# Reordering of the token-mixer output accumulation in PSUM (residual product before attention product) and of the output phase's spill loads

A Trainium2 kernel in raw Bass, reviewed for correctness before it was run.

## The reference

~~~python
import numpy as np
import jax
import jax.numpy as jnp
def _softmax(x, axis=-1):
    return jax.nn.softmax(x, axis=axis)
def _gelu(x):
    return jax.nn.gelu(x, approximate=True)
def _silu(x):
    return jax.nn.silu(x)
def _sigmoid(x):
    return jax.nn.sigmoid(x)
def _layernorm(x, axis=-1, eps=1e-05):
    m = jnp.mean(x, axis=axis, keepdims=True)
    v = jnp.var(x, axis=axis, keepdims=True)
    return (x - m) / jnp.sqrt(v + eps)
def _scatter_add(tgt, idx, src, axis=0):
    return tgt.at[idx].add(src)
def _segment_sum(src, seg, n):
    return jax.ops.segment_sum(src, seg, n)
kernel_name = 'mk_early_fusion_d1_tok_img1024_r4_0a5bd6'
def setup_inputs(seed: int=0):
    np.random.seed(seed)
    _w = jnp.asarray
    def _rec_inputs():
        import jax
        import jax.numpy as jnp
        _rk = jax.random.key(seed)
        x = 7.22013e-05 + 1.00017 * jax.random.normal(jax.random.fold_in(_rk, 1), (32, 64, 256, 4), jnp.float32)
        txt = -1.32754e-10 + 0.999995 * jax.random.normal(jax.random.fold_in(_rk, 2), (32, 128, 256), jnp.float32)
        return (x, txt)
    x, txt = _rec_inputs()
    def _L0_tok_setup():
        import jax, jax.numpy as jnp
        import numpy as np
        B, F, L, H, D = (8, 64, 256, 4, 64)
        MODEL = H * F
        WIN = 128
        def _local_mask():
            m = np.ones((L, L), dtype=bool)
            m = np.tril(m, WIN - 1)
            m = np.triu(m, -(WIN - 1))
            return jnp.asarray(m)
        def _flatten(y):
            n = y.shape[0]
            return y.transpose(0, 2, 3, 1).reshape(n, L, -1)
        key = jax.random.key(seed)
        ks = jax.random.split(key, 12)
        s = lambda n: 1.0 / np.sqrt(n)
        xav = np.sqrt(6.0 / (L + L))
        return {'x': jax.random.normal(ks[0], (B, F, L, H), jnp.float32), 'Wq_w': jax.random.normal(ks[1], (D, F), jnp.float32) * s(F), 'Wq_b': jnp.zeros((D,), jnp.float32), 'Wk_w': jax.random.normal(ks[2], (D, F), jnp.float32) * s(F), 'Wk_b': jnp.zeros((D,), jnp.float32), 'Wv_w': jax.random.normal(ks[3], (D, F), jnp.float32) * s(F), 'Wv_b': jnp.zeros((D,), jnp.float32), 'w_bias': jax.random.uniform(ks[4], (L, L), jnp.float32, -xav, xav), 'out_w': jax.random.normal(ks[5], (H * D, MODEL), jnp.float32) * s(H * D), 'out_b': jnp.zeros((MODEL,), jnp.float32), 'ln_g': jnp.ones((MODEL,), jnp.float32), 'ln_b': jnp.zeros((MODEL,), jnp.float32), 'local_mask': _local_mask()}
    _L0_tok_all = _L0_tok_setup()
    _L0_tok_in = {k: v for k, v in _L0_tok_all.items() if k in ('Wq_w', 'Wq_b', 'Wk_w', 'Wk_b', 'Wv_w', 'Wv_b', 'w_bias', 'out_w', 'out_b', 'ln_g', 'ln_b', 'local_mask')}
    del _L0_tok_all
    def _L0_attn_setup():
        import jax, jax.numpy as jnp
        import numpy as np
        EMBED_DIM = 256
        NUM_HEADS = 16
        HEAD_DIM = EMBED_DIM // NUM_HEADS
        NUM_LANDMARKS = 64
        REG = 1e-06
        BATCH = 2
        SEQ = 2048
        def _sq_dists(X, L):
            Xn = jnp.sum(X * X, axis=-1, keepdims=True)
            Ln = jnp.sum(L * L, axis=-1, keepdims=True)
            XL = jnp.einsum('bhnd,bhkd->bhnk', X, L)
            return jnp.maximum(Xn + jnp.swapaxes(Ln, -2, -1) - 2.0 * XL, 0.0)
        key = jax.random.key(seed)
        ks = jax.random.split(key, 10)
        s = 0.02
        inp = {'query': jax.random.normal(ks[0], (BATCH, SEQ, EMBED_DIM), dtype=jnp.float32), 'Wq': jax.random.normal(ks[1], (EMBED_DIM, EMBED_DIM), dtype=jnp.float32) * s, 'bq': jnp.zeros((EMBED_DIM,), jnp.float32), 'Wk': jax.random.normal(ks[2], (EMBED_DIM, EMBED_DIM), dtype=jnp.float32) * s, 'bk': jnp.zeros((EMBED_DIM,), jnp.float32), 'Wv': jax.random.normal(ks[3], (EMBED_DIM, EMBED_DIM), dtype=jnp.float32) * s, 'bv': jnp.zeros((EMBED_DIM,), jnp.float32), 'Wo': jax.random.normal(ks[4], (EMBED_DIM, EMBED_DIM), dtype=jnp.float32) * s, 'bo': jnp.zeros((EMBED_DIM,), jnp.float32), 'temperature': jnp.asarray(float(HEAD_DIM), jnp.float32), 'landmark_idx': jnp.arange(NUM_LANDMARKS, dtype=jnp.int32) * (SEQ // NUM_LANDMARKS)}
        return inp
    _L0_attn_all = _L0_attn_setup()
    _L0_attn_in = {k: v for k, v in _L0_attn_all.items() if k in ('Wq', 'bq', 'Wk', 'bk', 'Wv', 'bv', 'Wo', 'bo', 'temperature', 'landmark_idx')}
    del _L0_attn_all
    def _L0_ffn_setup():
        import jax, jax.numpy as jnp
        import numpy as np
        B, S, D, H = (8, 256, 256, 1024)
        E, R = (3, 8)
        SCALING = 1.0 / R
        def _mole(x, W, b, A, Bm, Rw):
            gates = jax.nn.softmax(jnp.einsum('bsd,de->bse', x, Rw), axis=-1)
            base = jnp.einsum('bsd,dh->bsh', x, W) + b
            z = jnp.einsum('bsd,edr->ebsr', x, A)
            zg = z * jnp.transpose(gates, (2, 0, 1))[..., None]
            lora = jnp.einsum('ebsr,erh->bsh', zg, Bm)
            return base + SCALING * lora
        key = jax.random.key(seed)
        ks = jax.random.split(key, 12)
        s = lambda k, shape, scale: jax.random.normal(k, shape, dtype=jnp.float32) * scale
        return {'x': s(ks[0], (B, S, D), 1.0), 'W1': s(ks[1], (D, H), D ** (-0.5)), 'b1': jnp.zeros((H,), jnp.float32), 'A1': s(ks[2], (E, D, R), D ** (-0.5)), 'B1': s(ks[3], (E, R, H), 0.0) + s(ks[4], (E, R, H), R ** (-0.5)), 'R1': s(ks[5], (D, E), D ** (-0.5)), 'W2': s(ks[6], (H, D), H ** (-0.5)), 'b2': jnp.zeros((D,), jnp.float32), 'A2': s(ks[7], (E, H, R), H ** (-0.5)), 'B2': s(ks[8], (E, R, D), R ** (-0.5)), 'R2': s(ks[9], (H, E), H ** (-0.5))}
    _L0_ffn_all = _L0_ffn_setup()
    _L0_ffn_in = {k: v for k, v in _L0_ffn_all.items() if k in ('W1', 'b1', 'A1', 'B1', 'R1', 'W2', 'b2', 'A2', 'B2', 'R2')}
    del _L0_ffn_all
    return {'x': x, 'txt': txt, 'L0_tok_Wq_w': _L0_tok_in['Wq_w'], 'L0_tok_Wq_b': _L0_tok_in['Wq_b'], 'L0_tok_Wk_w': _L0_tok_in['Wk_w'], 'L0_tok_Wk_b': _L0_tok_in['Wk_b'], 'L0_tok_Wv_w': _L0_tok_in['Wv_w'], 'L0_tok_Wv_b': _L0_tok_in['Wv_b'], 'L0_tok_w_bias': _L0_tok_in['w_bias'], 'L0_tok_out_w': _L0_tok_in['out_w'], 'L0_tok_out_b': _L0_tok_in['out_b'], 'L0_tok_ln_g': _L0_tok_in['ln_g'], 'L0_tok_ln_b': _L0_tok_in['ln_b'], 'L0_tok_local_mask': _L0_tok_in['local_mask'], 'L0_attn_Wq': _L0_attn_in['Wq'], 'L0_attn_bq': _L0_attn_in['bq'], 'L0_attn_Wk': _L0_attn_in['Wk'], 'L0_attn_bk': _L0_attn_in['bk'], 'L0_attn_Wv': _L0_attn_in['Wv'], 'L0_attn_bv': _L0_attn_in['bv'], 'L0_attn_Wo': _L0_attn_in['Wo'], 'L0_attn_bo': _L0_attn_in['bo'], 'L0_attn_temperature': _L0_attn_in['temperature'], 'L0_attn_landmark_idx': _L0_attn_in['landmark_idx'], 'L0_ffn_W1': _L0_ffn_in['W1'], 'L0_ffn_b1': _L0_ffn_in['b1'], 'L0_ffn_A1': _L0_ffn_in['A1'], 'L0_ffn_B1': _L0_ffn_in['B1'], 'L0_ffn_R1': _L0_ffn_in['R1'], 'L0_ffn_W2': _L0_ffn_in['W2'], 'L0_ffn_b2': _L0_ffn_in['b2'], 'L0_ffn_A2': _L0_ffn_in['A2'], 'L0_ffn_B2': _L0_ffn_in['B2'], 'L0_ffn_R2': _L0_ffn_in['R2']}
def reference(x, txt, L0_tok_Wq_w, L0_tok_Wq_b, L0_tok_Wk_w, L0_tok_Wk_b, L0_tok_Wv_w, L0_tok_Wv_b, L0_tok_w_bias, L0_tok_out_w, L0_tok_out_b, L0_tok_ln_g, L0_tok_ln_b, L0_tok_local_mask, L0_attn_Wq, L0_attn_bq, L0_attn_Wk, L0_attn_bk, L0_attn_Wv, L0_attn_bv, L0_attn_Wo, L0_attn_bo, L0_attn_temperature, L0_attn_landmark_idx, L0_ffn_W1, L0_ffn_b1, L0_ffn_A1, L0_ffn_B1, L0_ffn_R1, L0_ffn_W2, L0_ffn_b2, L0_ffn_A2, L0_ffn_B2, L0_ffn_R2):
    import jax
    import jax.numpy as jnp
    def _L0_tok_ref(x, Wq_w, Wq_b, Wk_w, Wk_b, Wv_w, Wv_b, w_bias, out_w, out_b, ln_g, ln_b, local_mask):
        import jax, jax.numpy as jnp
        import numpy as np
        B, F, L, H, D = (8, 64, 256, 4, 64)
        MODEL = H * F
        WIN = 128
        def _local_mask():
            m = np.ones((L, L), dtype=bool)
            m = np.tril(m, WIN - 1)
            m = np.triu(m, -(WIN - 1))
            return jnp.asarray(m)
        def _flatten(y):
            n = y.shape[0]
            return y.transpose(0, 2, 3, 1).reshape(n, L, -1)
        def proj(w, b):
            y = jnp.einsum('nclh,dc->ndlh', x, w) + b[None, :, None, None]
            return _flatten(y)
        q = proj(Wq_w, Wq_b)
        k = proj(Wk_w, Wk_b)
        v = proj(Wv_w, Wv_b)
        wb = w_bias * local_mask.astype(w_bias.dtype)
        ew = jnp.exp(wb)
        ek = jnp.exp(k)
        num = jnp.einsum('ts,nsd->ntd', ew, ek * v)
        den = jnp.einsum('ts,nsd->ntd', ew, ek)
        y = jax.nn.sigmoid(q) * num / den
        h = y @ out_w + out_b + _flatten(x)
        mu = jnp.mean(h, axis=-1, keepdims=True)
        var = jnp.mean(jnp.square(h - mu), axis=-1, keepdims=True)
        return (h - mu) * jax.lax.rsqrt(var + 1e-05) * ln_g + ln_b
    def _L0_attn_ref(query, Wq, bq, Wk, bk, Wv, bv, Wo, bo, temperature, landmark_idx):
        import jax, jax.numpy as jnp
        import numpy as np
        EMBED_DIM = 256
        NUM_HEADS = 16
        HEAD_DIM = EMBED_DIM // NUM_HEADS
        NUM_LANDMARKS = 64
        REG = 1e-06
        BATCH = 2
        SEQ = 2048
        def _sq_dists(X, L):
            Xn = jnp.sum(X * X, axis=-1, keepdims=True)
            Ln = jnp.sum(L * L, axis=-1, keepdims=True)
            XL = jnp.einsum('bhnd,bhkd->bhnk', X, L)
            return jnp.maximum(Xn + jnp.swapaxes(Ln, -2, -1) - 2.0 * XL, 0.0)
        b, n, _ = query.shape
        Q = (query @ Wq.T + bq).reshape(b, n, NUM_HEADS, HEAD_DIM).transpose(0, 2, 1, 3)
        K = (query @ Wk.T + bk).reshape(b, n, NUM_HEADS, HEAD_DIM).transpose(0, 2, 1, 3)
        V = (query @ Wv.T + bv).reshape(b, n, NUM_HEADS, HEAD_DIM).transpose(0, 2, 1, 3)
        landmarks = K[:, :, landmark_idx, :]
        C_Q = _sq_dists(Q, landmarks)
        C_K = _sq_dists(K, landmarks)
        W_sq = C_K[:, :, landmark_idx, :]
        Phi_Q = jnp.exp(-C_Q / temperature)
        Phi_K = jnp.exp(-C_K / temperature)
        W_kernel = jnp.exp(-W_sq / temperature) + REG * jnp.eye(NUM_LANDMARKS, dtype=query.dtype)
        Z = jnp.einsum('bhnk,bhnd->bhkd', Phi_K, V)
        Y = jnp.linalg.solve(W_kernel, Z)
        out_unnorm = jnp.einsum('bhnk,bhkd->bhnd', Phi_Q, Y)
        Phi_K_sum = jnp.sum(Phi_K, axis=-2)[..., None]
        norm = jnp.einsum('bhnk,bhko->bhno', Phi_Q, jnp.linalg.solve(W_kernel, Phi_K_sum))
        norm = jnp.maximum(norm, 1e-10)
        out = out_unnorm / norm
        out = out.transpose(0, 2, 1, 3).reshape(b, n, EMBED_DIM)
        return out @ Wo.T + bo
    def _L0_ffn_ref(x, W1, b1, A1, B1, R1, W2, b2, A2, B2, R2):
        import jax, jax.numpy as jnp
        import numpy as np
        B, S, D, H = (8, 256, 256, 1024)
        E, R = (3, 8)
        SCALING = 1.0 / R
        def _mole(x, W, b, A, Bm, Rw):
            gates = jax.nn.softmax(jnp.einsum('bsd,de->bse', x, Rw), axis=-1)
            base = jnp.einsum('bsd,dh->bsh', x, W) + b
            z = jnp.einsum('bsd,edr->ebsr', x, A)
            zg = z * jnp.transpose(gates, (2, 0, 1))[..., None]
            lora = jnp.einsum('ebsr,erh->bsh', zg, Bm)
            return base + SCALING * lora
        h = _mole(x, W1, b1, A1, B1, R1)
        h = jax.nn.relu(h)
        return _mole(h, W2, b2, A2, B2, R2)
    h = _L0_tok_ref(x, L0_tok_Wq_w, L0_tok_Wq_b, L0_tok_Wk_w, L0_tok_Wk_b, L0_tok_Wv_w, L0_tok_Wv_b, L0_tok_w_bias, L0_tok_out_w, L0_tok_out_b, L0_tok_ln_g, L0_tok_ln_b, L0_tok_local_mask)
    h = jnp.concatenate([h, txt], axis=1)
    h = h + _L0_attn_ref(_layernorm(h, axis=-1), L0_attn_Wq, L0_attn_bq, L0_attn_Wk, L0_attn_bk, L0_attn_Wv, L0_attn_bv, L0_attn_Wo, L0_attn_bo, L0_attn_temperature, L0_attn_landmark_idx)
    h = h + _L0_ffn_ref(_layernorm(h, axis=-1), L0_ffn_W1, L0_ffn_b1, L0_ffn_A1, L0_ffn_B1, L0_ffn_R1, L0_ffn_W2, L0_ffn_b2, L0_ffn_A2, L0_ffn_B2, L0_ffn_R2)
    return h
_drawn_inputs = setup_inputs
def setup_inputs(seed=0):
    import zlib
    import numpy as np
    out = dict(_drawn_inputs(seed))
    spreads = {'L0_tok_Wq_b': (0.0, 2.0),
     'L0_tok_Wk_b': (0.0, 2.0),
     'L0_tok_Wv_b': (0.0, 0.1),
     'L0_tok_out_b': (0.0, 0.1),
     'L0_tok_ln_g': (1.0, 0.2),
     'L0_tok_ln_b': (0.0, 0.1),
     'L0_attn_bq': (0.0, 0.8),
     'L0_attn_bk': (0.0, 0.8),
     'L0_attn_bv': (0.0, 0.268),
     'L0_attn_bo': (0.0, 0.1),
     'L0_ffn_b1': (0.0, 0.1),
     'L0_ffn_b2': (0.0, 0.1)}
    factors = {'L0_tok_w_bias': 8.0, 'L0_attn_Wq': 8.0, 'L0_attn_Wk': 8.0, 'L0_attn_Wv': 4.573}
    for name, (base, spread) in spreads.items():
        noise = np.random.default_rng([zlib.crc32(name.encode()), seed]).standard_normal(out[name].shape)
        drawn = base * np.exp(spread * noise) if base else spread * noise
        out[name] = jnp.asarray(drawn.astype(out[name].dtype))
    for name, factor in factors.items():
        out[name] = (out[name] * factor).astype(out[name].dtype)
    return out
~~~

## The kernel before

This version passed the check below.

Parts that the change does not touch are left out, as marked.

~~~python
from contextlib import ExitStack
import concourse.bass as bass
import numpy as np
from concourse import mybir
ALU = mybir.AluOpType
ACT = mybir.ActivationFunctionType
F32 = mybir.dt.float32
I32 = mybir.dt.int32
FR = mybir.dt.float32r
U8 = mybir.dt.uint8
AX_X = mybir.AxisListType.X
P = 128
N = 32
C, L, HT = 64, 256, 4
M = C * HT
NT = 3
T = NT * P
HA, DA = 16, 16
NL = 64
R = DA + 1
F = 1024
FC = F // P
E, RK = 3, 8
ER = E * RK
GATED = ER + E
GE = GATED + GATED % 2
G3 = 32
NB = 8
SMALL = 16
EPS = 1e-5
REG = 1e-6
# ... lines 32 to 70 left out
class Ring:
    def __init__(self, order, free, banks, own={}, shared=range(NB)):
        self.order, self.free = order, free
        rest = [job[:2] for job in order if job[0] not in own]
# ... lines 75 to 78 left out
    def bank(self, stage, i=0):
        return self.of[stage, i]
    def wait(self, eng, stage, i, x, waited=()):
        at = next(n for n, job in enumerate(self.order) if job[:2] == (stage, i))
        own = self.order[at][2]
        turn, back, n = x.s + own, 0, at
        while True:
# ... lines 86 to 93 left out
            if isinstance(s, int) and s >= N:
                continue
            if before in waited and own - back - skew <= 0 or isinstance(s, int) and s < 0:
                return
            jobs = sum(1 for job in self.order if job[0] == before)
# ... lines 99 to 101 left out
def landmark_tables(nc, ins, slots, t):
    hpc = P // slots
    with ExitStack() as ctx, nc.Block() as block:
        def sb(name, shape, dt=F32):
            return ctx.enter_context(nc.sbuf_tensor(f"{name}_{slots}", shape, dt))
# ... lines 107 to 112 left out
        loaded = t.semaphore("tables_loaded")
        link_sem = t.semaphore("tables_step")
        product = t.semaphore("tables_product")
# ... lines 116 to 120 left out
        plain = {"wkv": "wkv", "wq": "wq_tok", "res": "res", "ow": "ow", "ew": "w_bias", "mask8": "mask",
                 "attn_bq": "bq", "attn_bk": "bk", "attn_wfq": "wa_q", "attn_wfk": "wa_k", "attn_wfv": "wa_v"}
        weights_loads = [(a[name][tuple(slice(None) for _ in a[name].shape)], ins[source])
                         for name, source in plain.items()]
        weights_loads += [(a[name][:, :], ins[name].broadcast_to([P, M])) for name in ("ln_g", "ln_b", "bv")]
        weights_loads += [(a["x"][C:C + 1, u, :, :].rearrange("p l h -> p (l h)"), ins["one_row"]) for u in range(2)]
        weights = t.semaphore("a_weights")
        mask_ready = t.semaphore("a_mask_ready")
        wa_high = t.semaphore("a_wa_high")
# ... lines 130 to 185 left out
        def _(pe):
            pe.wait_ge(link_sem, known["all"])
            pe.matmul(t.banks[2][:, 0:2], spread[:, :, :].rearrange("p h k -> p (h k)"), both[:, :],
                      start=True, stop=True)
            for c in range(NT):
                mm = pe.matmul(t.banks[1][:, c * slots:(c + 1) * slots], hot[:, c * P:(c + 1) * P],
                               pick[:, 0:slots], start=True, stop=True, skip_group_check=True)
            mm.then_inc(product, 1)
def count_tokens(nc, ins, banks, marks, number):
    with ExitStack() as ctx, nc.Block() as block:
        def sb(name, shape, dt=F32):
            return ctx.enter_context(nc.sbuf_tensor("count_" + name, shape, dt))
# ... lines 198 to 204 left out
        loaded = ctx.enter_context(nc.semaphore("count_loaded"))
        link_sem = ctx.enter_context(nc.semaphore("count_step"))
        summed = ctx.enter_context(nc.semaphore("count_summed"))
# ... lines 208 to 237 left out
        def _(pe):
            pe.wait_ge(link_sem, known["first"])
            pe.matmul(banks[1][0:NL, 0:1], tri[:, 1, :], first[:, :], start=True, stop=True)
            pe.matmul(banks[0][0:1, 0:1], ones[:, :], first[:, :], start=True, stop=True).then_inc(summed, 1)
RSQRT_STEPS = 18
RSQRT_SEED = 0x5F3759DF
# ... lines 244 to 277 left out
def systems_tensors(nc, ctx, slots):
    CPO = HA * slots // P // 2
    shapes = {"wkv": [C + 1, 2 * C], "wq": [C + 1, C],
              "res": [C + 1, HT, P],
              "ow": [P, 2, M], "ew": [P, 2, L],
              "mask8": [P, 2, L // 4],
              "maskf": [P, 2, L], "ln_g": [P, M], "ln_b": [P, M], "bv": [P, M],
              "x": [C + 1, 2, L, HT],
              "bd": [P, CPO, P],
              "st": [P, 2 + NT, 6],
# ... lines 288 to 294 left out
    return {n: ctx.enter_context(nc.sbuf_tensor(f"a_{n}_{slots}", shape, types.get(n, F32)))
            for n, shape in shapes.items()}
def systems_phase(nc, ins, t, slots, spill):
    hpc = P // slots
    CH = HA // hpc
    CPO = CH // 2
    TL = T + slots
    TB = max(1, CH * P // 512)
    TW = CH * P // TB
    ZB = 1 if slots == SMALL else 2
    CZ = CH // ZB
    sfx = f"_{slots}"
    with ExitStack() as ctx, nc.Block() as block:
        def sb(name, shape, dt=F32):
            return ctx.enter_context(nc.sbuf_tensor("a_" + name + sfx, shape, dt))
        def sem(name):
            return t.semaphore("a_" + name)
        a = t.systems
        wkv, wq, res, ow, ew, ln_g, ln_b, bv, X, BD, ST, VA = (
            a[n] for n in ("wkv", "wq", "res", "ow", "ew", "ln_g", "ln_b", "bv", "x", "bd", "st", "va"))
        wa = {n: a["attn_w" + n] for n in "qkv"}
        ba = {n: a["attn_b" + n] for n in "qk"}
        EK = sb("ek", [P, 2, 2, 2, M])
        EQ = sb("eq", [P, 2, 2, L])
        DE = sb("de", [P, 2, L])
        YT = sb("yt", [P, 2, 2, L])
        RS = sb("rs", [P, 6, 2 + NT])
        H0 = sb("h0", [P, 2, M])
        H = sb("h", [P, 2, NT, M])
        XN = sb("xn", [P, 2, NT, M])
        XT = sb("xt", [P, 2, 2, TL], FR)
        KT, QT = sb("kt", [P, 2, 2, TL], FR), sb("qt", [P, 2, 2, T], FR)
        KW, QW = sb("kw", [P, 2, TL]), sb("qw", [P, 2, T])
        KS, QS = sb("ks", [P, 2, 2, TL], FR), sb("qs", [P, 2, 2, T], FR)
        LL = sb("ll", [P, 2, CH, P], FR)
        LN = sb("ln", [P, CH])
        LD = sb("ld", [P, CH, slots])
        CK = sb("ck", [P, 2, TL])
        PK = sb("pk", [P, 2, CH, TL])
        PQ = sb("pq", [P, 2, CH, T])
        PN = sb("pn", [P, NT, CH * P])
        ZM = sb("zm", [P, CZ, hpc, R])
        Z = sb("z", [P, 2, CH, R])
        W = sb("w", [P, 2, CH, slots])
        order = ([("kv", 0, 0), ("kv", 1, 0), ("q", 0, 0), ("den", 0, 0), ("num", 0, 0)]
                 + [("cq", i, 3) for i in range(CH)] + [("t", i, 3) for i in range(NT * TB)]
                 + [("xt", 0, 2), ("xt", 1, 2)] + [("z", i, 3) for i in range(ZB)]
# ... lines 342 to 346 left out
        h0_made = free["h"] = Signal(sem("h0_made"), 2)
        ring = Ring(order, free, t.banks, own={"den": (5,), "num": (6,), "h": (7,)}, shared=range(5))
        x_loaded = [sem(f"x_loaded{i}") for i in range(2)]
        txt_loaded = [sem(f"txt_loaded{i}") for i in range(2)]
# ... lines 351 to 375 left out
        def _(sy):
            def load_x(x):
                if x.follows(2):
                    sy.wait_ge(ready["h"].sem, ready["h"].upto(x, back=2))
                sy.dma_start(X[0:C, x.par, :, :].rearrange("p l h -> p (l h)"),
                             ins["x"][bass.ds(x.s, 1)].rearrange("n c l -> c (n l)")).then_inc(x_loaded[x.par], 16)
            def load_txt(x):
                if x.follows(2):
                    sy.wait_ge(h_stored[x.par], dma_count(x, back=2))
                if x.follows(2):
                    sy.wait_ge(xn_made.sem, xn_made.upto(x, back=2))
                sy.dma_start(H[:, x.par, 2, :], ins["txt"][bass.ds(x.s, 1)].rearrange("n p m -> p (n m)"))\
                    .then_inc(txt_loaded[x.par], 16)
            def store_h(x):
                sy.wait_ge(h_made.sem, h_made.upto(x))
                sy.dma_start(spill.h[bass.ds(x.s, 1)].rearrange("n p k -> p (n k)"),
                             H[:, x.par, :, :].rearrange("p c m -> p (c m)")).then_inc(h_stored[x.par], 16)
            def store_pq(x):
                sy.wait_ge(pq_made.sem, pq_made.upto(x))
                sy.dma_start(spill.pq[bass.ds(x.s, 1)].rearrange("n p k -> p (n k)"),
                             PQ[:, x.par, :, :].rearrange("p c m -> p (c m)")).then_inc(pq_stored[x.par], 16)
            def store_w(x):
                rows = bass.ds(x.s * (HA * slots), HA * slots)
                sy.wait_ge(w_made.sem, w_made.upto(x))
                sy.dma_start(spill.w[rows, :].rearrange("(q p) k -> p q k", p=P), W[:, x.par, :, :])\
                    .then_inc(w_stored[x.par], 16)
            def store_z(x):
                rows = bass.ds(x.s * (HA * slots), HA * slots)
                sy.wait_ge(z_made.sem, z_made.upto(x))
                sy.dma_start(spill.z[rows, :].rearrange("(q p) k -> p q k", p=P), Z[:, x.par, :, :])\
                    .then_inc(z_stored[x.par], 16)
            pipeline(sy, [(1, load_txt), (5, store_z), (0, load_x), (2, store_h), (4, store_w), (4, store_pq)],
                     peel=8)
            for stored in (h_stored, pq_stored, z_stored, w_stored):
                for i in range(2):
                    sy.wait_ge(stored[i], 16 * N // 2)
        @block.tensor
        def _(pe):
            def kv(i):
                def step(x):
                    pe.wait_ge(x_loaded[x.par], dma_count(x))
                    ring.wait(pe, "kv", i, x)
                    o = ring.bank("kv", i)[:, :].rearrange("p (a n) -> p a n", a=2)
                    for h in range(HT):
                        mm = pe.matmul(o[:, :, h * C:(h + 1) * C], X[:, x.par, i * P:(i + 1) * P, h],
                                       wkv[:, :].rearrange("p (a n) -> p a n", a=2), start=True, stop=True,
                                       skip_group_check=True)
                    mm.then_inc(ready["kv"].sem, 1)
                return step
            def q(i):
                def step(x):
                    ring.wait(pe, "q", i, x)
                    for h in range(HT):
                        mm = pe.matmul(ring.bank("q")[(h % 2) * C:(h % 2 + 1) * C, (h // 2) * L:(h // 2 + 1) * L],
                                       wq[:, :], X[:, x.par, :, h], start=True, stop=True, skip_group_check=True)
                    mm.then_inc(ready["q"].sem, 1)
                return step
            def mix(stage, which):
                def step(x):
                    if which:
                        pe.wait_ge(free["kv"].sem, free["kv"].upto(x))
                    else:
                        pe.wait_ge(ek_made.sem, ek_made.upto(x))
                    ring.wait(pe, stage, 0, x)
                    for hp in range(2):
                        for sc in range(2):
                            mm = pe.matmul(ring.bank(stage)[:, hp * L:(hp + 1) * L],
                                           EK[:, x.par, sc, which, hp * P:(hp + 1) * P], ew[:, sc, :],
                                           start=(sc == 0), stop=(sc == 1), skip_group_check=True)
                    mm.then_inc(ready[stage].sem, 1)
                return step
            def h(i):
                def step(x):
                    pe.wait_ge(free["num"].sem, free["num"].upto(x))
                    ring.wait(pe, "h", i, x, ("num",))
                    for tc in range(2):
                        o = ring.bank("h")[:, tc * M:(tc + 1) * M]
                        for hp in range(2):
                            pe.matmul(o, YT[:, x.par, hp, tc * P:(tc + 1) * P], ow[:, hp, :],
                                      start=(hp == 0), stop=False, skip_group_check=True)
                        for hh in range(HT):
                            mm = pe.matmul(o[:, hh // 2 * P:(hh // 2 + 1) * P], X[:, x.par, tc * P:(tc + 1) * P, hh],
                                           res[:, hh, :], start=False, stop=(hh == HT - 1), skip_group_check=True)
                    mm.then_inc(ready["h"].sem, 1)
                return step
            def xt(i):
                def step(x):
                    pe.wait_ge(xn_made.sem, xn_made.upto(x))
                    ring.wait(pe, "xt", i, x)
                    o = ring.bank("xt", i)
                    for c in range(NT):
                        pe.transpose(o[:, c * P:(c + 1) * P], XN[:, x.par, c, i * P:(i + 1) * P], t.ident[:, :])
                    for c in range(NT):
                        mm = pe.matmul(o[:, T:T + P], XN[:, x.par, c, i * P:(i + 1) * P], t.gather[:, c, :],
                                       start=(c == 0), stop=(c == NT - 1), skip_group_check=True)
                    mm.then_inc(ready["xt"].sem, 1)
                return step
            def project(stage, i):
                w, width = (wa["k"], TL) if stage == "ak" else (wa["q"], T)
                def step(x):
                    pe.wait_ge(free["xt"].sem, free["xt"].upto(x))
                    ring.wait(pe, stage, i, x, ("xt",))
                    mm = product(pe, ring.bank(stage, i)[:, 0:width],
                                 [(w[:, :, kc, i * P:(i + 1) * P], XT[:, :, kc, 0:width]) for kc in range(2)],
                                 True, True)
                    mm.then_inc(ready[stage].sem, 1)
                return step
            def v(i):
                def step(x):
                    ring.wait(pe, "v", i, x)
                    mm = product(pe, ring.bank("v", i)[:, 0:M],
                                 [(XT[:, :, kc, i * P:(i + 1) * P], wa["v"][:, :, kc, :]) for kc in range(2)],
                                 True, True)
                    mm.then_inc(ready["v"].sem, 1)
                return step
            def distance(stage, i):
                src, sq, width, made = (KT, KS, TL, "ak") if stage == "ck" else (QT, QS, T, "aq")
                def step(x):
                    pe.wait_ge(free[made].sem, free[made].upto(x))
                    pe.wait_ge(ll_made.sem, ll_made.upto(x))
                    ring.wait(pe, stage, i, x, (made,))
                    o = ring.bank(stage, i)[:, 0:width]
                    product(pe, o, [(LL[:, :, i, :], src[:, :, i // CPO, 0:width])], True, False)
                    pe.wait_ge(square_low[made].sem, square_low[made].upto(x, i // CPO))
                    pe.matmul(o, BD[:, i % CPO, :], sq[:, 0, i // CPO, 0:width], start=False, stop=False)
                    pe.matmul(o, BD[:, i % CPO, :], sq[:, 1, i // CPO, 0:width], start=False, stop=True)\
                        .then_inc(ready[stage].sem, 1)
                return step
            def turned(i):
                c, b = i // TB, i % TB
                def step(x):
                    pe.wait_ge(pk_made.sem, pk_made.upto(x))
                    ring.wait(pe, "t", i, x)
                    for n in range(TW // P):
                        mm = pe.transpose(ring.bank("t", i)[:, n * P:(n + 1) * P],
# ... lines 511 to 513 left out
            def z(i):
                def step(x):
                    pe.wait_ge(free["t"].sem, free["t"].upto(x))
                    pe.wait_ge(free["v"].sem, free["v"].upto(x))
                    ring.wait(pe, "z", i, x, ("v", "t",))
                    for n in range(CZ):
                        c = i * CZ + n
                        for k in range(NT):
                            mm = pe.matmul(ring.bank("z", i)[:, n * hpc * R:(n + 1) * hpc * R],
                                           PN[:, k, c * P:(c + 1) * P],
                                           VA[:, x.par, k, c * hpc:(c + 1) * hpc, :].rearrange("p h r -> p (h r)"),
                                           start=(k == 0), stop=(k == NT - 1), skip_group_check=True)
                    mm.then_inc(ready["z"].sem, 1)
                return step
            step_of = {"kv": kv, "q": q, "h": h, "xt": xt, "v": v, "t": turned, "z": z,
                       "den": lambda i: mix("den", 0), "num": lambda i: mix("num", 1)}
            step_of |= {s: (lambda i, s=s: project(s, i)) for s in ("ak", "aq")}
            step_of |= {s: (lambda i, s=s: distance(s, i)) for s in ("ck", "cq")}
            pipeline(pe, [(skew, step_of[stage](i)) for stage, i, skew in order], peel=6)
        @block.scalar
        def _(act):
            def exp_k(x):
                for i in range(2):
                    act.wait_ge(ready["kv"].sem, ready["kv"].upto(x, i))
                    if x.follows(2):
                        act.wait_ge(ready["num"].sem, ready["num"].upto(x, back=2))
                    act.activation(EK[:, x.par, i, 0, :], ring.bank("kv", i)[:, 0:M], ACT.Exp).then_inc(ek_made.sem, 1)
            def exp_q(x):
# ... lines 542 to 594 left out
            def kernels_q(x):
                for i in range(CH):
                    act.wait_ge(free["cq"].sem, free["cq"].upto(x, i))
                    if x.follows(2):
                        act.wait_ge(pq_stored[x.par], dma_count(x, back=2))
                    act.activation(PQ[:, x.par, i, :], CK[:, i % 2, 0:T], ACT.Exp, scale=t.rate[:, 0:1])\
                        .then_inc(pq_made.sem, 1)
            if CH == 2:
# ... lines 603 to 644 left out
        def _(ve):
            def v_exp_k(i):
                def step(x):
                    ve.wait_ge(ek_made.sem, ek_made.upto(x, i))
                    if x.follows(2):
                        ve.wait_ge(ready["num"].sem, ready["num"].upto(x, back=2))
                    ve.tensor_tensor(EK[:, x.par, i, 1, :], EK[:, x.par, i, 0, :], ring.bank("kv", i)[:, M:2 * M],
                                     ALU.mult).then_inc(free["kv"].sem, 1)
                return step
            def denominator(x):
                ve.wait_ge(ready["den"].sem, ready["den"].upto(x))
                ve.wait_ge(free["q"].sem, free["q"].upto(x))
                if x.follows(1):
                    ve.wait_ge(free["num"].sem, free["num"].upto(x, back=1))
                ve.scalar_tensor_tensor(out=DE[:, :, :], in0=EQ[:, x.par, :, :], scalar=1.0,
                                        in1=ring.bank("den")[:, :].rearrange("p (a l) -> p a l", a=2),
# ... lines 661 to 666 left out
            def y(x):
                ve.wait_ge(de_made.sem, de_made.upto(x))
                ve.wait_ge(ready["num"].sem, ready["num"].upto(x))
                if x.follows(2):
                    ve.wait_ge(ready["h"].sem, ready["h"].upto(x, back=2))
                ve.tensor_tensor(YT[:, x.par, :, :], DE[:, :, :],
                                 ring.bank("num")[:, :].rearrange("p (a l) -> p a l", a=2), ALU.mult)\
                    .then_inc(free["num"].sem, 1)
            def stats_before(x):
                if isinstance(x.s, int) and x.s == 0:
# ... lines 677 to 764 left out
            def right_sides(x):
                for i in range(ZB):
# ... lines 767 to 777 left out
                    if x.follows(2):
                        ve.wait_ge(z_stored[x.par], dma_count(x, back=2))
                    own = Z[:, x.par, i * CZ:(i + 1) * CZ, :]
                    ve.tensor_reduce(own, ZM[:, :, :, :].rearrange("p c h r -> p c r h"), AX_X, ALU.add)\
                        .then_inc(zr_made.sem, 1)
                    ve.wait_ge(zr_made.sem, zr_made.upto(x, i))
                    ve.tensor_scalar(own, own, t.reg[:, 1:2], None, ALU.mult).then_inc(z_made.sem, 1)
            after, at_once = ([(3, clamp("ck"))], []) if CH == 2 else ([], [(2, clamp("ck"))])
            pipeline(ve, [(0, v_exp_k(0)), (0, v_exp_k(1)), (1, stats(2), 1)] + after + [
# ... lines 787 to 790 left out
def solve_phase(nc, ins, t, slots, spill):
    GB = N * HA // P if slots == SMALL else 1
    TURNS = N * HA // P // GB
    HALVES = 2 if GB % 2 == 0 else 1
    GH = GB // HALVES
    halves = [slice(h * GH, (h + 1) * GH) for h in range(HALVES)]
    rows = slots + R
    sfx = f"_{slots}"
    with ExitStack() as ctx, nc.Block() as block:
        def sb(name, shape, dt=F32):
            return ctx.enter_context(nc.sbuf_tensor("s_" + name + sfx, shape, dt))
        def sem(name):
            return t.semaphore("s_" + name)
        A = sb("a", [P, GB, rows, slots])
        ZL = sb("zl", [P, GB, slots, R])
        YO = sb("yo", [P, GB, slots, R])
        DI = sb("di", [P, GB, slots])
        ROW = sb("row", [P, GB, slots])
        PR = sb("pr", [P, GB, rows, slots]) if slots == SMALL else \
            sb("pr", [P, GB, (rows + 1) * (rows + 1) // 4])
        RD = sb("rd", [P, GB, rows])
# ... lines 812 to 832 left out
        STEPS = 9 * slots - 6
        w_sys = spill.w.rearrange("(g p k) j -> p g (k j)", p=P, k=slots)
        z_sys = spill.z.rearrange("(g p k) r -> p g (k r)", p=P, k=slots)
        y_sys = spill.y.rearrange("(g p k) r -> p g (k r)", p=P, k=slots)
        @block.sync
        def _(sy):
            def load(turn):
                sy.dma_start(A[:, :, 0:slots, :].rearrange("p g k j -> p g (k j)"),
                             w_sys[:, bass.ds(turn * GB, GB), :]).then_inc(loaded, 16)
                sy.dma_start(ZL[:, :, :, :].rearrange("p g k r -> p g (k r)"),
                             z_sys[:, bass.ds(turn * GB, GB), :]).then_inc(loaded, 16)
            def store(turn):
                sy.wait_ge(moved, turn * HALVES + HALVES)
                sy.dma_start(y_sys[:, bass.ds(turn * GB, GB), :],
                             YO[:, :, :, :].rearrange("p g k r -> p g (k r)")).then_inc(stored, 16)
            load(0)
# ... lines 849 to 864 left out
        def _(po):
# ... lines 866 to 869 left out
            po.wait_ge(high, len(splits) + 1)
            low = slice(G3, 2 * G3)
            po.tensor_tensor(t.lora_b[low, :], lora_b[low, :], t.lora_b[low, :], ALU.subtract)
        @block.vector
# ... lines 874 to 930 left out
def output_phase(nc, ins, out, t, slots, spill):
    hpc = P // slots
    CH = HA // hpc
    sfx = f"_{slots}"
    with ExitStack() as ctx, nc.Block() as block:
        def sb(name, shape, dt=F32):
            return ctx.enter_context(nc.sbuf_tensor("b_" + name + sfx, shape, dt))
        def sem(name):
            return t.semaphore("b_" + name)
        wo, w1, w2, lo_b, bo, r1 = t.wo, t.w1, t.w2, t.lora_b, t.bo, t.r1
        PQ = sb("pq", [P, 2, CH, T])
        YL = sb("yl", [P, 2, CH, R])
        YY = sb("yy", [P, 2, CH, hpc, R])
        NM = sb("nm", [P, NT, HA])
        NR = sb("nr", [P, NT, HA])
        O = sb("o", [P, NT, M])
        OT = sb("ot", [P, 2, 2, T], FR)
        H = sb("h", [P, 2, NT, M])
        H2 = sb("h2", [P, 2, NT, M])
        ST, RS = sb("st", [P, NT, 6]), sb("rs", [P, 6, NT])
        XN = sb("xn", [P, NT, M])
        XF = sb("xf", [P, 2, T])
        XT = sb("xt", [P, 2, 2, 2, T], FR)
        HID = sb("hid", [P, 2, 2, FC, T], FR)
        gate_buffers = [{n: sb(f"{n}{i}", shape) for n, shape in
                         (("mx", [P, NT]), ("d", [P, NT, E]), ("e", [P, NT, E]), ("sum", [P, NT]),
                          ("rec", [P, NT]), ("gate", [P, NT, E]), ("zg", [P, NT, 3, G3]))} for i in range(2)]
        ZT = [sb(f"zt{i}", [3 * G3, T], FR) for i in range(2)]
        OUT = sb("out", [P, 2, NT, M])
        order = ([("ot", 0, 1), ("ot", 1, 1), ("hid", 0, 2), ("hid", 1, 2), ("g2", 0, 3), ("hid", 2, 2)]
                 + [("w", i, 1) for i in range(NT)] + [("hid", i, 2) for i in range(3, FC)]
                 + [("y", 0, 2), ("xt", 0, 1), ("xt", 1, 1), ("y", 1, 2)] + [("o", i, 0) for i in range(NT)]
                 + [("r", 0, 1), ("y", 2, 2), ("g1", 0, 1)])
        per = {stage: sum(1 for job in order if job[0] == stage) for stage, _, _ in order}
        ready = {s: Signal(sem("ready_" + s), n) for s, n in per.items()}
        free = {s: Signal(sem("free_" + s), n) for s, n in per.items()}
        ring = Ring(order, free, t.banks, own={"y": (5, 6, 7), "g1": (4,)}, shared=range(5))
        ones_set = sem("ones_set")
        pq_loaded = [sem(f"pq_loaded{i}") for i in range(2)]
        y_loaded = [sem(f"y_loaded{i}") for i in range(2)]
        h_loaded = [sem(f"h_loaded{i}") for i in range(2)]
        out_stored = [sem(f"out_stored{i}") for i in range(2)]
        yy_made = Signal(sem("yy_made"), 1)
        hb_made = Signal(sem("hb_made"), 1)
        norm_made = Signal(sem("norm_made"), 2 * NT)
        stat = Signal(sem("stat"), NT)
        rs_made = Signal(sem("rs_made"), RSQRT_STEPS)
        xn_made = Signal(sem("xn_made"), NT)
        ot_high = Signal(sem("ot_high"), 2)
        xf_made = Signal(sem("xf_made"), 2)
        xt_high = Signal(sem("xt_high"), 2)
        hid_high = Signal(sem("hid_high"), FC)
        zt_high = [Signal(sem(f"zt_high{i}"), 1) for i in range(2)]
        lora_added = Signal(sem("lora_added"), NT)
        logits = [Signal(sem("logits0"), 2), Signal(sem("logits1"), 2 * NT)]
        exps = [Signal(sem(f"exps{i}"), 1) for i in range(2)]
        gates = [Signal(sem(f"gates{i}"), 3) for i in range(2)]
        gated = [free["r"], Signal(sem("gated1"), NT)]
        @block.sync
        def _(sy):
            def load(x):
                if x.follows(2):
                    sy.wait_ge(ready["o"].sem, ready["o"].upto(x, back=2))
                sy.dma_start(PQ[:, x.par, :, :].rearrange("p c m -> p (c m)"),
                             spill.pq[bass.ds(x.s, 1)].rearrange("n p k -> p (n k)")).then_inc(pq_loaded[x.par], 16)
                if x.follows(2):
                    sy.wait_ge(yy_made.sem, yy_made.upto(x, back=2))
                sy.dma_start(YL[:, x.par, :, :],
                             spill.y[bass.ds(x.s * (HA * slots), HA * slots), :].rearrange("(q p) r -> p q r", p=P))\
                    .then_inc(y_loaded[x.par], 16)
                if x.follows(2):
                    sy.wait_ge(free["w"].sem, free["w"].upto(x, back=2))
                sy.dma_start(H[:, x.par, :, :].rearrange("p c m -> p (c m)"),
                             spill.h[bass.ds(x.s, 1)].rearrange("n p k -> p (n k)")).then_inc(h_loaded[x.par], 16)
            def store(x):
                sy.wait_ge(free["y"].sem, free["y"].upto(x))
                sy.dma_start(out[bass.ds(x.s, 1)].rearrange("n (c p) m -> p (n c) m", p=P), OUT[:, x.par, :, :])\
                    .then_inc(out_stored[x.par], 16)
            pipeline(sy, [(3, store), (0, load)], peel=6)
            for i in range(2):
                sy.wait_ge(out_stored[i], 16 * N // 2)
        @block.tensor
        def _(pe):
            def o(i):
                def step(x):
                    pe.wait_ge(pq_loaded[x.par], dma_count(x))
                    pe.wait_ge(yy_made.sem, yy_made.upto(x))
                    ring.wait(pe, "o", i, x)
                    for c in range(CH):
                        mm = pe.matmul(ring.bank("o", i)[:, c * hpc * R:(c + 1) * hpc * R],
                                       PQ[:, x.par, c, i * P:(i + 1) * P],
                                       YY[:, x.par, c, :, :].rearrange("p h r -> p (h r)"), start=True, stop=True,
                                       skip_group_check=True)
                    mm.then_inc(ready["o"].sem, 1)
                return step
            def turn(stage, i, src, made):
                def step(x):
                    pe.wait_ge(made.sem, made.upto(x))
                    ring.wait(pe, stage, i, x)
                    for c in range(NT):
                        mm = pe.transpose(ring.bank(stage, i)[:, c * P:(c + 1) * P], src[:, c, i * P:(i + 1) * P],
                                          t.ident[:, :])
                    mm.then_inc(ready[stage].sem, 1)
                return step
            def w(i):
                def step(x):
                    pe.wait_ge(free["ot"].sem, free["ot"].upto(x))
                    ring.wait(pe, "w", i, x, ("ot",))
                    mm = product(pe, ring.bank("w", i)[:, 0:M],
                                 [(OT[:, :, kc, i * P:(i + 1) * P], wo[:, :, kc, :]) for kc in range(2)], True, True)
                    mm.then_inc(ready["w"].sem, 1)
                return step
            def r(i):
                def step(x):
                    pe.wait_ge(free["xt"].sem, free["xt"].upto(x))
                    ring.wait(pe, "r", i, x, ("xt",))
                    for c in range(NT):
                        for kc in range(2):
                            mm = pe.matmul(ring.bank("r")[:, c * P:(c + 1) * P],
                                           XF[:, kc, c * P:(c + 1) * P], r1[:, kc, :],
                                           start=(kc == 0), stop=(kc == 1), skip_group_check=True)
                    mm.then_inc(ready["r"].sem, 1)
                return step
            def g(n):
                stage = ("g1", "g2")[n]
                def step(x):
                    pe.wait_ge(gated[n].sem, gated[n].upto(x))
                    ring.wait(pe, stage, 0, x)
                    for c in range(NT):
                        mm = pe.transpose(ring.bank(stage)[0:3 * G3, c * P:(c + 1) * P],
# ... lines 1061 to 1064 left out
            def hid(i):
                def step(x):
                    pe.wait_ge(free["xt"].sem, free["xt"].upto(x))
                    ring.wait(pe, "hid", i, x, ("xt",))
                    own = slice(i * P, (i + 1) * P)
                    product(pe, ring.bank("hid", i)[:, 0:T],
                            [(w1[:, :, kc, own], XT[:, x.par, :, kc, :]) for kc in range(2)], True, False)
                    pe.wait_ge(free["g1"].sem, free["g1"].upto(x))
                    pe.matmul(ring.bank("hid", i)[:, 0:T], lo_b[:, own], ZT[0][:, :], start=False, stop=True)\
                        .then_inc(ready["hid"].sem, 1)
                return step
            def y(i):
                def step(x):
                    ring.wait(pe, "y", i, x)
                    for f in range(FC):
                        if i == 0:
# ... lines 1081 to 1086 left out
            def lora(x):
                pe.wait_ge(free["g2"].sem, free["g2"].upto(x))
                for i in range(NT):
                    pe.matmul(ring.bank("y", i)[:, 0:M], ZT[1][:, i * P:(i + 1) * P], lo_b[:, F:F + M], start=False,
                              stop=True, skip_group_check=True).then_inc(lora_added.sem, 1)
            step_of = {"o": o, "ot": lambda i: turn("ot", i, O, free["o"]), "w": w,
                       "xt": lambda i: turn("xt", i, XN, xn_made), "r": r, "y": y,
# ... lines 1094 to 1295 left out
def computation(nc, ins, out, banks, marks, semaphore, slots):
    hpc = P // slots
    CH = HA // hpc
    with ExitStack() as ctx:
        def sb(name, shape):
            return ctx.enter_context(nc.sbuf_tensor(f"{name}_{slots}", shape, F32))
        t, spill = Tables(banks, marks, semaphore), Spill()
        t.ident = sb("ident", [P, P])
        t.bd = sb("bd", [P, CH // 2, P])
# ... lines 1305 to 1310 left out
        spill.h = nc.dram_tensor(f"h_spill_{slots}", (N, P, NT * M), F32, kind="Internal").ap()
        spill.pq = nc.dram_tensor(f"pq_spill_{slots}", (N, P, CH * T), F32, kind="Internal").ap()
        spill.w = nc.dram_tensor(f"w_spill_{slots}", (N * HA * slots, slots), F32, kind="Internal").ap()
        spill.z = nc.dram_tensor(f"z_spill_{slots}", (N * HA * slots, R), F32, kind="Internal").ap()
        spill.y = nc.dram_tensor(f"y_spill_{slots}", (N * HA * slots, R), F32, kind="Internal").ap()
        with ExitStack() as scope:
            t.systems = systems_tensors(nc, scope, slots)
            landmark_tables(nc, ins, slots, t)
            systems_phase(nc, ins, t, slots, spill)
        def parts(name, shape):
            return ctx.enter_context(nc.sbuf_tensor(f"{name}_{slots}", shape, FR))
# ... lines 1322 to 1328 left out
def build(nc, ins, out):
    with ExitStack() as ctx:
        banks = [ctx.enter_context(nc.psum_tensor(f"bank{i}", [P, 512], F32)) for i in range(NB)]
        number = ctx.enter_context(nc.sbuf_tensor("number", [1, 1], I32))
        marks = {name: ctx.enter_context(nc.sbuf_tensor("marks_" + name, [NL, width], F32))
# ... lines 1334 to 1336 left out
        def semaphore(name):
            if name not in semaphores:
                semaphores[name] = ctx.enter_context(nc.semaphore(name))
# ... lines 1340 to 1345 left out
def kernel(x, txt, L0_tok_Wq_w, L0_tok_Wq_b, L0_tok_Wk_w, L0_tok_Wk_b, L0_tok_Wv_w, L0_tok_Wv_b, L0_tok_w_bias,
# ... lines 1347 to 1365 left out
    arrays = {
# ... lines 1367 to 1384 left out
        "lora_b": np.tile(np.concatenate([np.concatenate([a(L0_ffn_B1).reshape(ER, F), a(L0_ffn_B2).reshape(ER, M)], 1),
# ... lines 1386 to 1395 left out
    for name, array in arrays.items():
        array = np.ascontiguousarray(array)
        feeds[f"in_{name}"] = array
        ins[name] = nc.dram_tensor(f"in_{name}", array.shape, mybir.dt.from_np(array.dtype), kind="ExternalInput").ap()
    out = nc.dram_tensor("out", (N, T, M), F32, kind="ExternalOutput").ap()
# ... lines 1401 to 1403 left out
~~~

## The change

The tensor engine should not stand idle while the vector engine finishes `YT`. The residual products need only `X` and `res`, so they now go into the `h` bank first, and the `YT` by `ow` products are added after the wait on `free["num"]`. In the output phase the small `YL` load is issued ahead of the larger `PQ` load, so that the work that builds `YY` can begin sooner.

~~~diff
--- before.py
+++ after.py
@@ -445,18 +445,20 @@
                     mm.then_inc(ready[stage].sem, 1)
                 return step
             def h(i):
                 def step(x):
+                    ring.wait(pe, "h", i, x)
+                    for tc in range(2):
+                        for hh in range(HT):
+                            own = slice(tc * M + hh // 2 * P, tc * M + (hh // 2 + 1) * P)
+                            pe.matmul(ring.bank("h")[:, own], X[:, x.par, tc * P:(tc + 1) * P, hh], res[:, hh, :],
+                                      start=(hh % 2 == 0), stop=False, skip_group_check=True)
                     pe.wait_ge(free["num"].sem, free["num"].upto(x))
-                    ring.wait(pe, "h", i, x, ("num",))
                     for tc in range(2):
-                        o = ring.bank("h")[:, tc * M:(tc + 1) * M]
                         for hp in range(2):
-                            pe.matmul(o, YT[:, x.par, hp, tc * P:(tc + 1) * P], ow[:, hp, :],
-                                      start=(hp == 0), stop=False, skip_group_check=True)
-                        for hh in range(HT):
-                            mm = pe.matmul(o[:, hh // 2 * P:(hh // 2 + 1) * P], X[:, x.par, tc * P:(tc + 1) * P, hh],
-                                           res[:, hh, :], start=False, stop=(hh == HT - 1), skip_group_check=True)
+                            mm = pe.matmul(ring.bank("h")[:, tc * M:(tc + 1) * M],
+                                           YT[:, x.par, hp, tc * P:(tc + 1) * P], ow[:, hp, :],
+                                           start=False, stop=(hp == 1), skip_group_check=True)
                     mm.then_inc(ready["h"].sem, 1)
                 return step
             def xt(i):
                 def step(x):
@@ -989,16 +991,16 @@
         @block.sync
         def _(sy):
             def load(x):
                 if x.follows(2):
-                    sy.wait_ge(ready["o"].sem, ready["o"].upto(x, back=2))
-                sy.dma_start(PQ[:, x.par, :, :].rearrange("p c m -> p (c m)"),
-                             spill.pq[bass.ds(x.s, 1)].rearrange("n p k -> p (n k)")).then_inc(pq_loaded[x.par], 16)
-                if x.follows(2):
                     sy.wait_ge(yy_made.sem, yy_made.upto(x, back=2))
                 sy.dma_start(YL[:, x.par, :, :],
                              spill.y[bass.ds(x.s * (HA * slots), HA * slots), :].rearrange("(q p) r -> p q r", p=P))\
                     .then_inc(y_loaded[x.par], 16)
+                if x.follows(2):
+                    sy.wait_ge(ready["o"].sem, ready["o"].upto(x, back=2))
+                sy.dma_start(PQ[:, x.par, :, :].rearrange("p c m -> p (c m)"),
+                             spill.pq[bass.ds(x.s, 1)].rearrange("n p k -> p (n k)")).then_inc(pq_loaded[x.par], 16)
                 if x.follows(2):
                     sy.wait_ge(free["w"].sem, free["w"].upto(x, back=2))
                 sy.dma_start(H[:, x.par, :, :].rearrange("p c m -> p (c m)"),
                              spill.h[bass.ds(x.s, 1)].rearrange("n p k -> p (n k)")).then_inc(h_loaded[x.par], 16)
~~~

## The check

The check is the build for the chip, then a run in the instruction-level simulator with its race detector on. The run must end, and the outputs must be finite and agree with the reference within bounds. The ways it can end:

A. it passes
B. a data race: two accesses to the same memory (SBUF, PSUM or DRAM) that nothing orders, a PSUM bank conflict among them
C. a semaphore race: a wait that different increments can meet, or an increment or clear that is not ordered with a wait and can change what the wait sees
D. deadlock or hang: instructions wait on each other for ever, whether the build finds the cycle, the simulator stops, or the run times out
E. NaN or inf turns up in an output or on the way
F. wrong values: finite, but they differ from the reference by more than the check allows
G. a read of memory that was never written or still holds another tile's data, or an access out of bounds
H. the build refuses the kernel: no space, an operand or instruction that the hardware rules do not allow, or a check of the builder such as low-precision accumulation
I. the chip stops the program with an error

## The review, before the run

**Least trusted place: the start flags in `h`.** `ring.bank("h")` is bank 7, [128, 512] fp32, which is one whole 2 KiB bank. The first loop now opens four accumulation groups in it, over columns 0–127, 128–255, 256–383 and 384–511. Each opens with `start=(hh % 2 == 0)`, and none is finished before the next one opens.

The Trainium skill's page "PSUM — Partial Sum Buffer" says that a starting matmul clears the written bits of the whole 2 KiB bank in every quadrant it writes, not just those of its own columns. The data stay. A later matmul without start then overwrites wherever the bit is clear.

All outputs here cover 128 partitions, so every start clears all four quadrants:
- `tc=0, hh=0` clears all bits and sets 0–127; `hh=1` adds there.
- `tc=0, hh=2` clears all bits and sets 128–255; `hh=3` adds. Bits 0–127 are now clear.
- `tc=1, hh=0` clears all bits and sets 256–383; `hh=1` adds.
- `tc=1, hh=2` clears all bits and sets 384–511; `hh=3` adds.

When the second loop begins, only columns 384–511 have their bits set. Its matmuls are all `start=False`:
- `tc=0, hp=0` writes 0–255 with clear bits, so it overwrites the residual; `hp=1` adds.
- `tc=1, hp=0` writes 256–511. It overwrites 256–383 and adds only on 384–511.

Three quarters of the bank lose whatever `X` times `res` contributed. That is the skip term, and apparently `out_b` through the ones row of `X`. Only tokens 128–255, model columns 128–255 keep it. The skip term is of unit scale and feeds a layernorm, so the error is gross. Every value stays finite, because overwriting is well defined.

The old order was safe. `start=(hp == 0)` covered all 256 columns of one `tc`, everything else added to them, and that `tc` was complete before the next start. `skip_group_check=True` on every matmul here keeps the group check from objecting to the overlapping groups.

**Other uses of start in the shown code.** `mix`, `z`, `r` and the gather part of `xt` finish each group before the next start in that bank. None leaves a partial sum open across a start.

**Bank 7 reuse.** `own={..., "h": (7,)}` makes the previous trip's `h` the only earlier user. `ring.wait(pe, "h", i, x)` still precedes the first write. `free["h"]` has two increments per trip. The arithmetic that maps jobs to increments is left out, but it is unchanged. Dropping `("num",)` can only add a wait.

**X and res.** `kv` waits on `x_loaded[x.par]` earlier in the same in-order engine stream, and `q` already relies on that. `load_x` waits for `ready["h"]` two trips back, which is still raised by the last matmul. `res` is loaded with the other weights in the earlier block, as `wkv` is.

**YT.** Its reads remain behind `free["num"].upto(x)`. The vector engine's reuse waits on `ready["h"]`, which still comes after those reads.

**Semaphore counts and progress.** `ready["h"]` gets one increment per trip, as before. The two waits in `h` merely changed places with matmuls between them, so no new cycle appears.

**Output loads.** `YL` is guarded by `yy_made` and `PQ` by `ready["o"]`, both from trip x−2. Each keeps its own completion semaphore per parity. Both conditions depend only on loads and stores issued in earlier trips, so the swap cannot deadlock. `o` still waits on `pq_loaded` and `yy_made`.

**Shapes.** `own` is 128 columns wide, matching `res[:, hh, :]`. The `YT` output is 256 columns, matching `ow[:, hp, :]`.

Chances: A 7%, B 3%, C 1%, D 1%, E 1%, F 84%, G 1%, H 2%, I 0%.

Forecast: F

## The result

The version gave wrong values.

~~~text
output 0 (32, 384, 256): relative error 8.617e-01 (under 2e-2 is asked for); farthest at (30, 18, 206): -4.24677848815918 for 3.9762306213378906
~~~

## The repair

A later version passed the same check. Against the failing version:

~~~diff
--- before.py
+++ after.py
@@ -445,19 +445,19 @@
                     mm.then_inc(ready[stage].sem, 1)
                 return step
             def h(i):
                 def step(x):
                     ring.wait(pe, "h", i, x)
                     for tc in range(2):
                         for hh in range(HT):
                             own = slice(tc * M + hh // 2 * P, tc * M + (hh // 2 + 1) * P)
                             pe.matmul(ring.bank("h")[:, own], X[:, x.par, tc * P:(tc + 1) * P, hh], res[:, hh, :],
-                                      start=(hh % 2 == 0), stop=False, skip_group_check=True)
+                                      start=(tc == 0 and hh == 0), stop=False, skip_group_check=True)
                     pe.wait_ge(free["num"].sem, free["num"].upto(x))
                     for tc in range(2):
                         for hp in range(2):
                             mm = pe.matmul(ring.bank("h")[:, tc * M:(tc + 1) * M],
                                            YT[:, x.par, hp, tc * P:(tc + 1) * P], ow[:, hp, :],
                                            start=False, stop=(hp == 1), skip_group_check=True)
                     mm.then_inc(ready["h"].sem, 1)
                 return step
             def xt(i):
~~~

## Why

**The fault.** The residual loop opens a new accumulation group for every 128 columns of one PSUM bank, and all four stay open until the `YT` products arrive. The lines are:

`own = slice(tc * M + hh // 2 * P, tc * M + (hh // 2 + 1) * P)`
`start=(hh % 2 == 0), stop=False, skip_group_check=True)`

With M = 256 and P = 128, `own` takes columns 0–127, 128–255, 256–383 and 384–511 in turn. `ring.bank("h")` is bank 7, 512 fp32 wide, so all four ranges share one 2 KiB bank. Each output also covers all 128 partitions.

A start clears the written bits of the whole bank on the quadrants written, while the data stay. The order within one trip is:

- `tc=0, hh=0` starts: bits are set on 0–127 only; `hh=1` adds.
- `tc=0, hh=2` starts: bits on 0–127 are cleared, bits on 128–255 are set; `hh=3` adds.
- `tc=1, hh=0` starts: only 256–383 are set; `hh=1` adds.
- `tc=1, hh=2` starts: only 384–511 are set; `hh=3` adds.

The second loop runs entirely with `start=False`. Its `tc=0, hp=0` matmul finds clear bits on 0–255 and overwrites the residual there; `hp=1` adds. Its `tc=1, hp=0` matmul overwrites 256–383 and adds only on 384–511.

Three quarters of the bank therefore hold only `YT` times `ow`. Each sum is well defined and finite, so the run ends and only the comparison objects.

The tool's farthest point, `(30, 18, 206)`, is an image token in the first 128 rows, at a model column in 128–255. That is bank columns 128–255, one of the lost ranges. The error there, -4.25 for 3.98, fits a missing skip term. Errors elsewhere are expected too, because the result passes through a layernorm and an attention over all tokens.

The old order was safe. There `start=(hp == 0)` covered all 256 columns of one `tc`, and that half was complete before the second half's start cleared its bits.

**The repair.** One line changes, to `start=(tc == 0 and hh == 0)`. The single start clears the bank once. The first matmul on each of the other three ranges finds clear bits, overwrites the previous trip's data and sets the bits. Its partner adds, and all four `YT` products then add everywhere.

This cures the arithmetic and does not merely silence a check: the column ranges are disjoint, and every column gets exactly one first write per trip.

**Lines not involved.** The repair keeps the residual products first, `ring.wait(pe, "h", i, x)` without `("num",)`, and the swap of the `YL` and `PQ` loads. That version passed, so none of these is at fault. `skip_group_check=True` is also unchanged. By its name it bears on checking only; whether the group check would have refused the overlapping groups without it was not run.

**Not settled.** No run shows the bank contents, and the size 8.617e-01 is not derived from the lost terms.

## On a chip

Yes. The Trainium skill's page "PSUM — Partial Sum Buffer" reports as measured on trn2 that a second starting matmul in the same bank and quadrant clears the bits of a group still open, whose next accumulating matmul then overwrites its partial sum, with no error raised. The chip would silently drop the same residual terms; this version was not run on one.

## The review in hindsight

The review forecast F and named the cause. The deciding step was to write out the written bits after each start, ending in "When the second loop begins, only columns 384–511 have their bits set." From that it followed that the `start=False` products overwrite three quarters of the bank.

The run bears this out: the farthest error lies in a range the review listed as lost, and the repair touches only the start flag. The review also explained why the old order was safe. It cleared the load swap and the moved `ring.wait`, both of which survive in the passing version.

Its remark that `out_b` enters through the ones row of `X` was marked "apparently"; the packing is in lines left out, and nothing in the argument rests on it.

## What to carry to other kernels

When accumulation is reordered so that several column ranges of one PSUM bank are open together, write down the written bits after every start, for the whole bank and not just the columns named. While they are open, only the first matmul issued in that bank and quadrant may start; later groups on disjoint columns then find clear bits and overwrite by themselves in the quadrants that start wrote, so check that it wrote all of theirs. A group that spanned the bank's half in one instruction and was finished before the next start may become unsafe when it is split or left open. Here the result was finite and nothing raised an error, so only the comparison with the reference showed it.
